# Offsetting the count of four handshake semaphores by one priming increment in a two-layer graph-attention kernel

A Trainium2 kernel in raw Bass, reviewed for correctness before it was run.

## The reference

~~~python
import numpy as np
import jax
import jax.numpy as jnp
def _softmax(x, axis=-1):
    return jax.nn.softmax(x, axis=axis)
def _gelu(x):
    return jax.nn.gelu(x, approximate=True)
def _silu(x):
    return jax.nn.silu(x)
def _sigmoid(x):
    return jax.nn.sigmoid(x)
def _layernorm(x, axis=-1, eps=1e-05):
    m = jnp.mean(x, axis=axis, keepdims=True)
    v = jnp.var(x, axis=axis, keepdims=True)
    return (x - m) / jnp.sqrt(v + eps)
def _scatter_add(tgt, idx, src, axis=0):
    return tgt.at[idx].add(src)
def _segment_sum(src, seg, n):
    return jax.ops.segment_sum(src, seg, n)
kernel_name = 'mk_adj_preln_d2_adj_r2_4a2ce2'
def setup_inputs(seed: int=0):
    np.random.seed(seed)
    _w = jnp.asarray
    def _rec_inputs():
        import jax
        import jax.numpy as jnp
        _gk = jax.random.key(seed)
        x = -0.0005207 + 1.001 * jax.random.normal(jax.random.fold_in(_gk, 1), (4096, 128), jnp.float32)
        _w = (1.0 + jnp.arange(4096, dtype=jnp.float32)) ** (-0.5)
        _w = _w / _w.mean()
        _pij = jnp.clip(0.000488281 * _w[:, None] * _w[None, :], 0.0, 1.0)
        _a = jax.random.uniform(jax.random.fold_in(_gk, 2), (4096, 4096)) < _pij
        adj = _a.astype(jnp.int32)
        return (x, adj)
    x, adj = _rec_inputs()
    def _L0_gnn_setup():
        import jax, jax.numpy as jnp
        import numpy as np
        ALPHA = 0.2
        MASK_VAL = -9000000000000000.0
        key = jax.random.key(seed)
        k1, k2, k3, k4 = jax.random.split(key, 4)
        N, Fin, Fout = (4096, 128, 128)
        h = jax.random.normal(k1, (N, Fin), dtype=jnp.float32)
        adj = jax.random.randint(k2, (N, N), 0, 2, dtype=jnp.int32)
        W = jax.random.normal(k3, (Fin, Fout), dtype=jnp.float32) * 0.06
        a = jax.random.normal(k4, (2 * Fout, 1), dtype=jnp.float32) * 0.06
        return {'h': h, 'adj': adj, 'W': W, 'a': a}
    _L0_gnn_all = _L0_gnn_setup()
    _L0_gnn_in = {k: v for k, v in _L0_gnn_all.items() if k in ('W', 'a')}
    del _L0_gnn_all
    def _L1_gnn_setup():
        import jax, jax.numpy as jnp
        import numpy as np
        ALPHA = 0.2
        NEG_FILL = -9000000000000000.0
        key = jax.random.key(seed)
        k_h, k_adj, k_W, k_a = jax.random.split(key, 4)
        N, D_IN, D_OUT = (4096, 128, 128)
        h = jax.random.normal(k_h, (N, D_IN), dtype=jnp.float32)
        adj = jax.random.randint(k_adj, (N, N), 0, 2, dtype=jnp.int32)
        W = jax.random.normal(k_W, (D_IN, D_OUT), dtype=jnp.float32) * (1.414 * np.sqrt(2.0 / (D_IN + D_OUT)))
        a = jax.random.normal(k_a, (2 * D_OUT, 1), dtype=jnp.float32) * (1.414 * np.sqrt(2.0 / (2 * D_OUT + 1)))
        return {'h': h, 'adj': adj, 'W': W, 'a': a}
    _L1_gnn_all = _L1_gnn_setup()
    _L1_gnn_in = {k: v for k, v in _L1_gnn_all.items() if k in ('W', 'a')}
    del _L1_gnn_all
    return {'x': x, 'adj': adj, 'L0_gnn_W': _L0_gnn_in['W'], 'L0_gnn_a': _L0_gnn_in['a'], 'L1_gnn_W': _L1_gnn_in['W'], 'L1_gnn_a': _L1_gnn_in['a']}
def reference(x, adj, L0_gnn_W, L0_gnn_a, L1_gnn_W, L1_gnn_a):
    import jax
    import jax.numpy as jnp
    def _L0_gnn_ref(h, adj, W, a):
        import jax, jax.numpy as jnp
        import numpy as np
        ALPHA = 0.2
        MASK_VAL = -9000000000000000.0
        Fout = W.shape[1]
        Wh = h @ W
        a1, a2 = (a[:Fout, 0], a[Fout:, 0])
        e = (Wh @ a1)[:, None] + (Wh @ a2)[None, :]
        e = jnp.where(e > 0, e, ALPHA * e)
        e = jnp.where(adj > 0, e, MASK_VAL)
        attention = jax.nn.softmax(e, axis=1)
        h_prime = attention @ Wh
        return jax.nn.elu(h_prime)
    def _L1_gnn_ref(h, adj, W, a):
        import jax, jax.numpy as jnp
        import numpy as np
        ALPHA = 0.2
        NEG_FILL = -9000000000000000.0
        d_out = W.shape[1]
        Wh = h @ W
        Wh1 = Wh @ a[:d_out]
        Wh2 = Wh @ a[d_out:]
        e = Wh1 + Wh2.T
        e = jnp.where(e > 0, e, ALPHA * e)
        scores = jnp.where(adj > 0, e, NEG_FILL)
        attention = jax.nn.softmax(scores, axis=1)
        h_prime = attention @ Wh
        return jax.nn.elu(h_prime)
    h = jnp.maximum(_layernorm(x, axis=-1), 0.0)
    x = x + _L0_gnn_ref(h, adj, L0_gnn_W, L0_gnn_a)
    h = jnp.maximum(_layernorm(x, axis=-1), 0.0)
    x = x + _L1_gnn_ref(h, adj, L1_gnn_W, L1_gnn_a)
    return x
_drawn_inputs = setup_inputs
def setup_inputs(seed=0):
    import zlib
    import numpy as np
    out = dict(_drawn_inputs(seed))
    spreads = {}
    factors = {}
    for name, (base, spread) in spreads.items():
        noise = np.random.default_rng([zlib.crc32(name.encode()), seed]).standard_normal(out[name].shape)
        drawn = base * np.exp(spread * noise) if base else spread * noise
        out[name] = jnp.asarray(drawn.astype(out[name].dtype))
    for name, factor in factors.items():
        out[name] = (out[name] * factor).astype(out[name].dtype)
    return out
~~~

## The kernel before

This version passed the check below.

~~~python
from contextlib import ExitStack
import concourse.bass as bass
from concourse import mybir
P = 128
ALPHA = 0.2
MASKED = 9.0e15
EPS = 1e-5
ALU = mybir.AluOpType
ACT = mybir.ActivationFunctionType
AX = mybir.AxisListType
F32 = mybir.dt.float32
I32 = mybir.dt.int32
def make_identity(nc, ident, zeroed, made):
    with nc.Block() as block:
        @block.gpsimd
        def _(pool):
            nc.gpsimd.memset(ident[:, :], 0.0).then_inc(zeroed, 1)
            pool.wait_ge(zeroed, 1)
            nc.gpsimd.affine_select(out=ident[:, :], in_=ident[:, :], compare_op=ALU.not_equal, fill=1.0,
                                    base=0, pattern=[[-1, P]], channel_multiplier=1).then_inc(made, 1)
            pool.wait_ge(made, 1)
def general_layer(nc, layer, x_in, adj, w_in, a_in, out, x_sb, ident, room, psum):
    n = adj.shape[0]
    tiles = n // P
    with ExitStack() as ctx:
        def sem(name):
            return ctx.enter_context(nc.semaphore(f"general{layer}_{name}"))
        at = [0]
        def take(words):
            at[0] += words
            return room[:, at[0] - words:at[0]]
        adj_tile = take(n).bitcast(I32)
        score = take(n)
        prob = take(n)
        t_rows = take(n)
        v_all = take(n).rearrange("p (t f) -> p t f", f=P)
        probT = take(n).rearrange("p (t i) -> p t i", i=P)
        w_ext = take(P + 2)
        a_rep = take(2 * P)
        products = take(2 * P)
        wa2_rep = take(P)
        s_all = take(tiles)
        norm_tile = take(P)
        hT = take(P)
        norm = score.rearrange("p (t f) -> p t f", f=P)
        squares = prob.rearrange("p (t f) -> p t f", f=P)
        out_tile = take(P)
        pos = take(P)
        neg = take(P)
        mean = take(tiles)
        var = take(tiles)
        std = take(tiles)
        rstd = take(tiles)
        tmp = take(tiles)
        row_max = take(1)
        neg_max = take(1)
        row_sum = take(1)
        recip = take(1)
        _, psH, psV, psT, psP, psO = psum[0], psum[1], psum[2], psum[3], psum[4:6], psum[6]
        loaded = sem("loaded")
        wa_steps = sem("wa_steps")
        ln = sem("ln")
        norm_ready = sem("norm_ready")
        std_ready = sem("std_ready")
        h_transposed = sem("h_transposed")
        hT_ready = sem("hT_ready")
        projected = sem("projected")
        kept = sem("kept")
        adj_loaded = sem("adj_loaded")
        sc = sem("sc")
        exp_done = sem("exp_done")
        p_transposed = sem("p_transposed")
        probT_ready = sem("probT_ready")
        product = sem("product")
        ep = sem("ep")
        elu_exp = sem("elu_exp")
        stored = sem("stored")
        SC_STEPS, EP_STEPS = 8, 6
        groups = tiles // 4
        with nc.Block() as block:
            @block.sync
            def _(sp):
                if layer == 0:
                    sp.dma_start(x_sb[:, :, :], x_in.rearrange("(t p) f -> p t f", p=P)).then_inc(loaded, 16)
                sp.dma_start(w_ext[:, 0:P], w_in).then_inc(loaded, 16)
                sp.dma_start(a_rep, a_in.rearrange("c o -> o c").broadcast_to([P, 2 * P])).then_inc(loaded, 16)
                with sp.Fori(0, tiles) as i:
                    sp.wait_ge(sc, i * SC_STEPS)
                    sp.dma_start(adj_tile, adj[bass.ts(i, P), :]).then_inc(adj_loaded, 16)
                if layer == 1:
                    sp.wait_ge(ep, tiles * EP_STEPS)
                    sp.dma_start(out.rearrange("(t p) f -> p t f", p=P), x_sb[:, :, :]).then_inc(stored, 16)
                    sp.wait_ge(stored, 16)
            @block.tensor
            def _(pe):
                pe.wait_ge(loaded, 48 if layer == 0 else 32)
                pe.wait_ge(wa_steps, 4)
                with pe.Fori(0, tiles) as i:
                    pe.wait_ge(norm_ready, i + 1)
                    nc.tensor.transpose(psH[:, 0:P], norm_tile, ident[:, :]).then_inc(h_transposed, 1)
                    pe.wait_ge(hT_ready, i + 1)
                    nc.tensor.matmul(psV[:, 0:P + 2], hT, w_ext, start=True, stop=True)
                    nc.tensor.matmul(psT[:, 0:P], wa2_rep, hT, start=True, stop=True).then_inc(projected, 1)
                with pe.Fori(0, tiles) as i:
                    pe.wait_ge(exp_done, i + 1)
                    for g in range(groups):
                        if g < 2:
                            pe.wait_ge(probT_ready, i * groups)
                        else:
                            pe.wait_ge(probT_ready, i * groups + (g - 1))
                        for k in range(4):
                            j = 4 * g + k
                            last = nc.tensor.transpose(psP[g % 2][:, k * P:(k + 1) * P],
                                                       prob[:, j * P:(j + 1) * P], ident[:, :])
                        last.then_inc(p_transposed, 1)
                    pe.wait_ge(probT_ready, i * groups + groups)
                    pe.wait_ge(ep, i * EP_STEPS)
                    for j in range(tiles):
                        last = nc.tensor.matmul(psO[:, 0:P], probT[:, j, :], v_all[:, j, :],
                                                start=(j == 0), stop=(j == tiles - 1))
                    last.then_inc(product, 1)
            @block.scalar
            def _(act):
                act.wait_ge(ln, 6)
                nc.scalar.activation(std, var, ACT.Sqrt).then_inc(std_ready, 1)
                with act.Fori(0, tiles) as i:
                    act.wait_ge(h_transposed, i + 1)
                    nc.scalar.activation(hT, psH[:, 0:P], ACT.Relu).then_inc(hT_ready, 1)
                with act.Fori(0, tiles) as i:
                    act.wait_ge(sc, i * SC_STEPS + SC_STEPS)
                    nc.scalar.activation(prob, score, ACT.Exp, bias=neg_max, accum_out=row_sum).then_inc(exp_done, 1)
                    act.wait_ge(product, i)
                    for g in range(groups):
                        act.wait_ge(p_transposed, i * groups + (g + 1))
                        nc.scalar.activation(probT[:, 4 * g:4 * g + 4, :], psP[g % 2][:, 0:4 * P].rearrange("p (t i) -> p t i", i=P),
                                             ACT.Copy).then_inc(probT_ready, 1)
                    act.wait_ge(ep, i * EP_STEPS + 3)
                    nc.scalar.activation(neg, neg, ACT.Exp).then_inc(elu_exp, 1)
            @block.vector
            def _(dve):
                def run(count, base, signal, ops):
                    for k, op in enumerate(ops):
                        op().then_inc(signal, 1)
                        dve.wait_ge(signal, base + (count + k + 1))
                dve.wait_ge(loaded, 48 if layer == 0 else 32)
                for c in range(2):
                    nc.vector.tensor_tensor(products[:, c * P:(c + 1) * P], w_ext[:, 0:P], a_rep[:, c * P:(c + 1) * P],
                                            ALU.mult).then_inc(wa_steps, 1)
                dve.wait_ge(wa_steps, 2)
                nc.vector.reduce_sum(w_ext[:, P:P + 2], products.rearrange("p (c f) -> p c f", c=2), AX.X).then_inc(wa_steps, 1)
                dve.wait_ge(wa_steps, 3)
                nc.vector.tensor_copy(wa2_rep, w_ext[:, P + 1:P + 2].broadcast_to([P, P])).then_inc(wa_steps, 1)
                per_row = lambda v: v.unsqueeze(2).broadcast_to([P, tiles, P])
                run(0, 0, ln, [
                    lambda: nc.vector.reduce_sum(mean, x_sb[:, :, :], AX.X),
                    lambda: nc.vector.tensor_scalar(mean, mean, 1.0 / P, None, ALU.mult),
                    lambda: nc.vector.tensor_tensor(norm, x_sb[:, :, :], per_row(mean), ALU.subtract),
                    lambda: nc.vector.tensor_tensor(squares, norm, norm, ALU.mult),
                    lambda: nc.vector.reduce_sum(var, squares, AX.X),
                    lambda: nc.vector.tensor_scalar(var, var, 1.0 / P, EPS, ALU.mult, ALU.add)])
                dve.wait_ge(std_ready, 1)
                run(6, 0, ln, [
                    lambda: nc.vector.reciprocal(rstd, std),
                    lambda: nc.vector.tensor_tensor(tmp, rstd, rstd, ALU.mult),
                    lambda: nc.vector.tensor_tensor(tmp, tmp, var, ALU.mult),
                    lambda: nc.vector.tensor_scalar(tmp, tmp, -0.5, 1.5, ALU.mult, ALU.add),
                    lambda: nc.vector.tensor_tensor(rstd, rstd, tmp, ALU.mult),
                    lambda: nc.vector.tensor_tensor(norm, norm, per_row(rstd), ALU.mult)])
                with dve.Fori(0, tiles) as i:
                    nc.vector.tensor_copy(norm_tile, score[:, bass.ts(i, P)]).then_inc(norm_ready, 1)
                    dve.wait_ge(projected, i + 1)
                    nc.vector.tensor_copy(v_all[:, bass.ds(i, 1), :].rearrange("p t f -> p (t f)"), psV[:, 0:P])
                    nc.vector.tensor_copy(s_all[:, bass.ds(i, 1)], psV[:, P:P + 1])
                    nc.vector.tensor_copy(t_rows[:, bass.ts(i, P)], psT[:, 0:P]).then_inc(kept, 1)
                    dve.wait_ge(kept, i + 1)
                with dve.Fori(0, tiles) as i:
                    base = i * SC_STEPS
                    dve.wait_ge(adj_loaded, i * 16 + 16)
                    dve.wait_ge(product, i)
                    run(0, base, sc, [
                        lambda: nc.vector.tensor_scalar(score, t_rows, s_all[:, bass.ds(i, 1)], None, ALU.add),
                        lambda: nc.vector.scalar_tensor_tensor(score, score, ALPHA, score, ALU.mult, ALU.max),
                        lambda: nc.vector.tensor_scalar(prob, adj_tile, 0, None, ALU.is_gt),
                        lambda: nc.vector.tensor_tensor(score, score, prob, ALU.mult),
                        lambda: nc.vector.tensor_scalar(prob, prob, 1.0, MASKED, ALU.subtract, ALU.mult),
                        lambda: nc.vector.tensor_tensor(score, score, prob, ALU.add),
                        lambda: nc.vector.reduce_max(row_max, score, AX.X),
                        lambda: nc.vector.tensor_scalar(neg_max, row_max, -1.0, None, ALU.mult)])
                    dve.wait_ge(exp_done, i + 1)
                    dve.wait_ge(product, i + 1)
                    base_e = i * EP_STEPS
                    run(0, base_e, ep, [
                        lambda: nc.vector.reciprocal(recip, row_sum),
                        lambda: nc.vector.tensor_scalar(out_tile, psO[:, 0:P], recip, None, ALU.mult),
                        lambda: nc.vector.tensor_scalar(neg, out_tile, 0.0, None, ALU.min)])
                    run(3, base_e, ep, [
                        lambda: nc.vector.tensor_scalar(pos, out_tile, 0.0, -1.0, ALU.max, ALU.add)])
                    dve.wait_ge(elu_exp, i + 1)
                    x_t = x_sb[:, bass.ds(i, 1), :].rearrange("p t f -> p (t f)")
                    run(4, base_e, ep, [
                        lambda: nc.vector.tensor_tensor(pos, pos, neg, ALU.add),
                        lambda: nc.vector.tensor_tensor(x_t, x_t, pos, ALU.add)])
def build(nc, x, adj, w0, a0, w1, a1, out):
    n = adj.shape[0]
    tiles = n // P
    with ExitStack() as ctx:
        x_sb = ctx.enter_context(nc.sbuf_tensor("x_sb", [P, tiles, P], F32))
        ident = ctx.enter_context(nc.sbuf_tensor("ident", [P, P], F32))
        room = ctx.enter_context(nc.sbuf_tensor("room", [P, 7 * n + 1024], F32))
        psum = [ctx.enter_context(nc.psum_tensor(f"bank{b}", [P, 512], F32)) for b in range(8)]
        zeroed = ctx.enter_context(nc.semaphore("zeroed"))
        made = ctx.enter_context(nc.semaphore("made"))
        make_identity(nc, ident, zeroed, made)
        for layer, (w, a) in enumerate(((w0, a0), (w1, a1))):
            general_layer(nc, layer, x, adj, w, a, out, x_sb, ident, room, psum)
INPUTS = ["x", "adj", "L0_gnn_W", "L0_gnn_a", "L1_gnn_W", "L1_gnn_a"]
def kernel(**inputs):
    import numpy as np
    import concourse.bacc as bacc
    from concourse.bass_utils import run_bass_kernel_spmd
    nc = bacc.Bacc("TRN2", target_bir_lowering=False, num_devices=1)
    arrays, args = {}, []
    for name in INPUTS:
        arrays[f"in_{name}"] = np.ascontiguousarray(inputs[name])
        a = arrays[f"in_{name}"]
        args.append(nc.dram_tensor(f"in_{name}", a.shape, mybir.dt.from_np(a.dtype), kind="ExternalInput").ap())
    shape = inputs["x"].shape
    args.append(nc.dram_tensor("out_x", shape, F32, kind="ExternalOutput").ap())
    build(nc, *args)
    result = run_bass_kernel_spmd(nc, [arrays], core_ids=[0])
    return result.results[0]["out_x"]
~~~

## The change

Four semaphores (`sc`, `ep`, `product`, `probT_ready`) had first-trip waits on the value 0, which no increment stands behind. The change gives each a priming `sem_inc` by the engine that owns the count, placed after that engine's projection loop. Every wait and base on those semaphores moves up by one. Each first-trip wait then names a real increment, and the attention loop on the other engines starts only after the owner has finished issuing its projection phase.

~~~diff
--- before.py
+++ after.py
@@ -84,12 +84,12 @@
                     sp.dma_start(x_sb[:, :, :], x_in.rearrange("(t p) f -> p t f", p=P)).then_inc(loaded, 16)
                 sp.dma_start(w_ext[:, 0:P], w_in).then_inc(loaded, 16)
                 sp.dma_start(a_rep, a_in.rearrange("c o -> o c").broadcast_to([P, 2 * P])).then_inc(loaded, 16)
                 with sp.Fori(0, tiles) as i:
-                    sp.wait_ge(sc, i * SC_STEPS)
+                    sp.wait_ge(sc, i * SC_STEPS + 1)
                     sp.dma_start(adj_tile, adj[bass.ts(i, P), :]).then_inc(adj_loaded, 16)
                 if layer == 1:
-                    sp.wait_ge(ep, tiles * EP_STEPS)
+                    sp.wait_ge(ep, tiles * EP_STEPS + 1)
                     sp.dma_start(out.rearrange("(t p) f -> p t f", p=P), x_sb[:, :, :]).then_inc(stored, 16)
                     sp.wait_ge(stored, 16)
             @block.tensor
             def _(pe):
@@ -100,22 +100,23 @@
                     nc.tensor.transpose(psH[:, 0:P], norm_tile, ident[:, :]).then_inc(h_transposed, 1)
                     pe.wait_ge(hT_ready, i + 1)
                     nc.tensor.matmul(psV[:, 0:P + 2], hT, w_ext, start=True, stop=True)
                     nc.tensor.matmul(psT[:, 0:P], wa2_rep, hT, start=True, stop=True).then_inc(projected, 1)
+                pe.sem_inc(product, 1)
                 with pe.Fori(0, tiles) as i:
                     pe.wait_ge(exp_done, i + 1)
                     for g in range(groups):
                         if g < 2:
-                            pe.wait_ge(probT_ready, i * groups)
+                            pe.wait_ge(probT_ready, i * groups + 1)
                         else:
-                            pe.wait_ge(probT_ready, i * groups + (g - 1))
+                            pe.wait_ge(probT_ready, i * groups + g)
                         for k in range(4):
                             j = 4 * g + k
                             last = nc.tensor.transpose(psP[g % 2][:, k * P:(k + 1) * P],
                                                        prob[:, j * P:(j + 1) * P], ident[:, :])
                         last.then_inc(p_transposed, 1)
-                    pe.wait_ge(probT_ready, i * groups + groups)
-                    pe.wait_ge(ep, i * EP_STEPS)
+                    pe.wait_ge(probT_ready, i * groups + (groups + 1))
+                    pe.wait_ge(ep, i * EP_STEPS + 1)
                     for j in range(tiles):
                         last = nc.tensor.matmul(psO[:, 0:P], probT[:, j, :], v_all[:, j, :],
                                                 start=(j == 0), stop=(j == tiles - 1))
                     last.then_inc(product, 1)
@@ -125,17 +126,18 @@
                 nc.scalar.activation(std, var, ACT.Sqrt).then_inc(std_ready, 1)
                 with act.Fori(0, tiles) as i:
                     act.wait_ge(h_transposed, i + 1)
                     nc.scalar.activation(hT, psH[:, 0:P], ACT.Relu).then_inc(hT_ready, 1)
+                act.sem_inc(probT_ready, 1)
                 with act.Fori(0, tiles) as i:
-                    act.wait_ge(sc, i * SC_STEPS + SC_STEPS)
+                    act.wait_ge(sc, i * SC_STEPS + (SC_STEPS + 1))
                     nc.scalar.activation(prob, score, ACT.Exp, bias=neg_max, accum_out=row_sum).then_inc(exp_done, 1)
-                    act.wait_ge(product, i)
+                    act.wait_ge(product, i + 1)
                     for g in range(groups):
                         act.wait_ge(p_transposed, i * groups + (g + 1))
                         nc.scalar.activation(probT[:, 4 * g:4 * g + 4, :], psP[g % 2][:, 0:4 * P].rearrange("p (t i) -> p t i", i=P),
                                              ACT.Copy).then_inc(probT_ready, 1)
-                    act.wait_ge(ep, i * EP_STEPS + 3)
+                    act.wait_ge(ep, i * EP_STEPS + 4)
                     nc.scalar.activation(neg, neg, ACT.Exp).then_inc(elu_exp, 1)
             @block.vector
             def _(dve):
                 def run(count, base, signal, ops):
@@ -172,12 +174,14 @@
                     nc.vector.tensor_copy(v_all[:, bass.ds(i, 1), :].rearrange("p t f -> p (t f)"), psV[:, 0:P])
                     nc.vector.tensor_copy(s_all[:, bass.ds(i, 1)], psV[:, P:P + 1])
                     nc.vector.tensor_copy(t_rows[:, bass.ts(i, P)], psT[:, 0:P]).then_inc(kept, 1)
                     dve.wait_ge(kept, i + 1)
+                dve.sem_inc(sc, 1)
+                dve.sem_inc(ep, 1)
                 with dve.Fori(0, tiles) as i:
-                    base = i * SC_STEPS
+                    base = i * SC_STEPS + 1
                     dve.wait_ge(adj_loaded, i * 16 + 16)
-                    dve.wait_ge(product, i)
+                    dve.wait_ge(product, i + 1)
                     run(0, base, sc, [
                         lambda: nc.vector.tensor_scalar(score, t_rows, s_all[:, bass.ds(i, 1)], None, ALU.add),
                         lambda: nc.vector.scalar_tensor_tensor(score, score, ALPHA, score, ALU.mult, ALU.max),
                         lambda: nc.vector.tensor_scalar(prob, adj_tile, 0, None, ALU.is_gt),
@@ -186,10 +190,10 @@
                         lambda: nc.vector.tensor_tensor(score, score, prob, ALU.add),
                         lambda: nc.vector.reduce_max(row_max, score, AX.X),
                         lambda: nc.vector.tensor_scalar(neg_max, row_max, -1.0, None, ALU.mult)])
                     dve.wait_ge(exp_done, i + 1)
-                    dve.wait_ge(product, i + 1)
-                    base_e = i * EP_STEPS
+                    dve.wait_ge(product, i + 2)
+                    base_e = i * EP_STEPS + 1
                     run(0, base_e, ep, [
                         lambda: nc.vector.reciprocal(recip, row_sum),
                         lambda: nc.vector.tensor_scalar(out_tile, psO[:, 0:P], recip, None, ALU.mult),
                         lambda: nc.vector.tensor_scalar(neg, out_tile, 0.0, None, ALU.min)])
~~~

## The check

The check is the build for the chip, then a run in the instruction-level simulator with its race detector on. The run must end, and the outputs must be finite and agree with the reference within bounds. The ways it can end:

A. it passes
B. a data race: two accesses to the same memory (SBUF, PSUM or DRAM) that nothing orders, a PSUM bank conflict among them
C. a semaphore race: a wait that different increments can meet, or an increment or clear that is not ordered with a wait and can change what the wait sees
D. deadlock or hang: instructions wait on each other for ever, whether the build finds the cycle, the simulator stops, or the run times out
E. NaN or inf turns up in an output or on the way
F. wrong values: finite, but they differ from the reference by more than the check allows
G. a read of memory that was never written or still holds another tile's data, or an access out of bounds
H. the build refuses the kernel: no space, an operand or instruction that the hardware rules do not allow, or a check of the builder such as low-precision accumulation
I. the chip stops the program with an error

## The review, before the run

The arithmetic, tiling and buffers are untouched, so the risk lies in the counts and in the new increments. Here n = 4096, `tiles` = 32 and `groups` = 8.

**`sc`.** DVE is the only incrementer: `dve.sem_inc(sc, 1)`, then 8 per trip.
- With `base = i * SC_STEPS + 1`, the `run` waits go from 8i+2 to 8i+9, which are the real counts after each op.
- ACT waits for `i * SC_STEPS + (SC_STEPS + 1)` = 8i+9, so all eight steps are done before Exp.
- SP waits for 8i+1, so all of trip i-1 is done before `adj_tile` is overwritten.
- The last value is 257, and DVE itself waits for it.

**`ep`.** DVE is again the only incrementer: one prime, then 6 per trip.
- `base_e = i * EP_STEPS + 1` gives waits 6i+2..6i+4, 6i+5, then 6i+6 and 6i+7.
- ACT's 6i+4 is met exactly by the third op, the one that writes `neg`. The later `pos` op does not touch `neg`.
- PE's 6i+1 means trip i-1 has finished reading `psO`.
- The final store waits for 193 = 32·6+1, so the last update of `x_sb` is included.

**`product`.** PE is the only incrementer: one prime, then 1 per trip.
- DVE's top-of-trip wait i+1 and ACT's i+1 mean trips before i are finished.
- DVE's `dve.wait_ge(product, i + 2)` needs trip i's own last matmul before `psO` is read. Left at i+1, this wait would have let a stale read through, but it was moved.

**`probT_ready`.** ACT is the only incrementer: one prime, then 8 per trip.
- For g < 2, the wait 8i+1 means every copy of the previous trip is done.
- For g ≥ 2, the wait 8i+g means 8i+g-1 copies. That includes group g-2 of this trip, so the `psP[g % 2]` bank is free.
- The wait 8i+9 covers all eight copies before the product matmuls.
- No wait on any of the four semaphores is left at its old value.

**Deadlock.** Each prime follows a projection loop that waits on none of the four.
- DVE's projection loop needs only `projected` and `kept`. PE's needs `norm_ready` and `hT_ready`, and ACT's needs `h_transposed`.
- SP issues the x, W and a loads before its first wait on `sc`, so holding back the first `adj` load starves nobody.
- DVE primes `sc` before it waits for `adj_loaded`, so no cycle closes.

**Priming increments as ordering.** `pe.sem_inc(product, 1)` may fire when earlier matmuls are only dispatched; the Trainium skill's PSUM page warns of this for sequencer increments. No data edge depends on that: the first-trip waits it meets were waits on 0 before. The projection's results are still guarded by `projected` on the matmul and `kept` on the copy.

**Semaphore race.** Each prime precedes every engine increment of its semaphore in the same engine's program, and no second engine increments it. A count therefore identifies one sequence of events. In layer 1 the semaphores are entered afresh after layer 0's block ends, and the passing version already depended on that.

**Unchanged and safe.**
- `room` uses 6n+1606 words of 7n+1024, which fits.
- `psH`, `psV`, `psT`, `psP` and `psO` keep their banks and handshakes.
- `adj_loaded` has at most one DMA in flight.
- Numerics, masking and the in-place x update are the same.

**Builder.** The wait values stay affine in the loop index; `base` now adds a constant twice. The values reach 257, against 256 before, and `adj_loaded` already reached 512.

The least trusted place is the group of bare `sem_inc` calls. They mix sequencer increments with engine-completion increments on one semaphore, and a strict race detector might object. Program order on one engine, with each prime ahead of every engine increment of its semaphore, answers that objection.

Chances: A 84%, B 3%, C 6%, D 2%, E 0.5%, F 1%, G 0.5%, H 2.5%, I 0.5%.

Forecast: A

## The result

The version passed the check.

## Which parts matter

Each of these was run through the same check:

- the change without its part at lines 108 to 117 (from `pe.wait_ge(probT_ready, i * groups)`) of the kernel before: failed with a data race ("PsumBankConflict: PSUM bank conflict (core 0): Activation READ(bank4) and the earlier PE WRITE(bank4) both use PSUM bank 4, partitions 0-31, and nothing orders them: the earlier instruction is PE instruction #108 and engine Activation is only synchronized with PE instructions through #100. Two engines may not access one 2048-byte PSUM bank within the same 32-partition quadrant at the same time, reads included and whether or not their bytes overlap (here partitions 0-127 on PE and 0-127 on Activation): the bank is one single-ported RAM per partition and t")
- the change without its part at lines 129 to 132 (from `with act.Fori(0, tiles) as i:`) of the kernel before: failed with a data race ("RaceCondition: Single-core race (core 0) / READ(room) without proper synchronization with prior op WRITE(room) which is DVE instruction #152, but this READ is only synchronized with DVE instructions through #151. / Prior Instruction I-411 : DVE TensorScalarPtr wait:S[general0_sc]>=R[DVE_tmp_408] out=[dt.float32@room_set+26179:[[29696, 128], [1, 1]]] in=[dt.float32@room_set+26178:[[29696, 128], [1, 1]], -1] op0=AluOpType.mult reverse0=False op1=AluOpType.bypass reverse1=False apply_transpose=False is_tensor_scalar_addr=False is_scalar_tensor_tensor=False ")
- the change without its part at lines 176 to 191 (from `with dve.Fori(0, tiles) as i:`) of the kernel before: deadlocked ("DeadlockException: Deadlock detected! / simulate(): machine quiescent with 7 timeline(s) still parked — deadlock: /   core 0 I-246: parked on DeviceAcquire { device: Engine { engine: Activation, component: WAIT_STAGE }, role: OTHER, parts: DeviceParts { mask: 65535, mode: 0 } }")

## Why

The change holds because each of four counts gained one priming increment, and every wait and base on that count rose by one. A wait therefore still stands for the same completed work. The three runs with a part left out break this pairing in both directions.

**PE waits against the primed `probT_ready`.** With the prime, `pe.wait_ge(probT_ready, i * groups + g)` stands for 8i + g - 1 copies, so groups 0 to g-2 of this trip are out of PSUM. Group g-2 is the last user of `psP[g % 2]`.
- Leaving out the part at lines 108 to 117 keeps the prime but restores the old waits. The count 8i + g - 1 then stands for only 8i + g - 2 copies, so group g-2 may still be being read.
- The run failed there with a PSUM bank conflict on bank 4, which is `psP[0]`.
- The numbers fit the first trip. The projection loop issues 32 × 3 = 96 PE instructions, so group 0 is #97–#100, group 1 is #101–#104 and group 2 is #105–#108. Activation was synchronized through #100, the end of group 0, and the conflicting write was #108, the end of group 2.

**ACT wait against the primed `sc`.** `act.wait_ge(sc, i * SC_STEPS + (SC_STEPS + 1))` covers all eight score steps.
- The part at lines 129 to 132 holds this wait, the `product` wait and the point where `act.sem_inc(probT_ready, 1)` is inserted. Without it the wait is 8 on the first trip, and the prime supplies one of those 8, so only seven steps are covered.
- The tool named DVE #152 as the write not waited for. DVE issues 4 + 6 + 6 instructions, then 32 × 4 = 128 in the projection loop, so the eighth score step is #152. It writes `neg_max`, which Exp reads as its bias. The printed offset 26179 is that of `neg_max` in `room`.

**The primes themselves.** The part at lines 176 to 191 holds the `sc` and `ep` primes as well as the bases.
- Without it, SP stops at `sp.wait_ge(sc, i * SC_STEPS + 1)`, which stands before the first `adj_tile` load. DVE stops at `dve.wait_ge(adj_loaded, i * 16 + 16)`, which stands before its first increment of `sc`. Each waits for the other.
- The run deadlocked. The printed text shows a parked Activation wait stage, and the SP–DVE cycle is read from the code.
- In the full change `dve.sem_inc(sc, 1)` comes before the `adj_loaded` wait, so the cycle never closes.

**Places that rest on counting alone.**
- `dve.wait_ge(product, i + 2)` covers trip i's own last matmul before `psO` is read. At i + 1 it would be met one trip early (not run).
- The final store waits for 32·6 + 1 = 193. At 192 it would miss the last update of `x_sb` (not run).
- `act.wait_ge(ep, i * EP_STEPS + 4)` covers the step that writes `neg`. At +3 it would not (not run).
- Dropping only `pe.sem_inc(product, 1)` would leave DVE waiting for `product` 1 before any score exists, while PE waits for `exp_done` (not run).

**What stays open.** Each left-out part holds several lines, and each run shows only its first failure. Some raised waits may carry no order of their own. PE's g < 2 wait and its `ep` wait follow `exp_done`, and ACT issues Exp after the previous trip's copies and after waiting on `sc`. No run isolates them.

## On a chip

The Trainium skill's PSUM page says that a sequencer-only increment can fire once earlier engine work is merely dispatched, so on a chip the `product` and `probT_ready` primes may arrive before their engine's projection work has finished; the `sc` and `ep` primes come after `dve.wait_ge(kept, i + 1)`. By the code no data depends on a prime for completion, since `projected` and `kept` are attached to engine instructions. No chip run is shown.

## The review in hindsight

The forecast was right. The deciding step was recomputing each wait as prime plus completed work: 8i+g standing for 8i+g-1 copies, and 8i+9 standing for all eight score steps. The runs with the PE part and the ACT part left out fail at exactly those two margins.

The sentence "DVE primes `sc` before it waits for `adj_loaded`, so no cycle closes" names the order whose removal led to the deadlock.

The review put its least trust in the bare `sem_inc` calls, on the thought that a strict detector might object to mixing them with engine increments. It closed this with program order on one engine, each prime preceding every engine increment of its semaphore and no second engine incrementing it, and the pass agrees. No real flaw stands out.

## What to carry to other kernels

When a semaphore's count is shifted by a priming increment, list every wait and every computed base on it, across all engines, and restate each as prime plus finished steps. A wait left at the old value is met one step early: here that gave a PSUM bank conflict in one run and an unsynchronized read in another. Raised waits without the prime can deadlock, so check that the prime comes before any wait on its own engine that cannot be met until the prime has fired.
